# A change to a kernel

A Trainium2 kernel in Tile. Each change is traced through the code before it is run; then its result is given, and at the end why.

## The inputs

From the reference program:

~~~python
kernel_name = 'mk_adj_ffn_d2_adj_256_076f19'
~~~

The reference program's inputs, by name, type and shape:

~~~text
x: float32 [2708, 256]
adj: float32 [2708, 2708]
L0_gnn_weight: float32 [256, 256]
L0_gnn_conv_weight1: float32 [256, 1]
L0_gnn_conv_weight2: float32 [256, 1]
L0_gnn_bias: float32 [256]
L0_ffn_ln1_w: float32 [256]
L0_ffn_ln2_w: float32 [256]
L0_ffn_wq: float32 [256, 256]
L0_ffn_wk: float32 [128, 256]
L0_ffn_wv: float32 [128, 256]
L0_ffn_wo: float32 [256, 256]
L0_ffn_router_w: float32 [8, 256]
L0_ffn_w1: float32 [8, 682, 256]
L0_ffn_w2: float32 [8, 256, 682]
L0_ffn_w3: float32 [8, 682, 256]
L1_gnn_W: float32 [256, 256]
L1_gnn_b: float32 [256]
L1_gnn_S: float32 [512]
L1_ffn_router_w: float32 [8, 256]
L1_ffn_w1: float32 [8, 682, 256]
L1_ffn_w2: float32 [8, 256, 682]
L1_ffn_w3: float32 [8, 682, 256]
~~~

## The kernel

This version passes the check below. Parts that the changes do not touch are left out, as marked.

~~~python
from contextlib import ExitStack, contextmanager
import numpy as np
import concourse.bass as bass
import concourse.tile as tile
from concourse import mybir
from concourse._compat import with_exitstack
from concourse.masks import make_causal_mask, make_identity
F32 = mybir.dt.float32
AF = mybir.ActivationFunctionType
ALU = mybir.AluOpType
AX = mybir.AxisListType
I32 = mybir.dt.int32
# ... lines 13 to 15 left out
PSUM = bass.MemoryType.PSUM
P = 128
# ... lines 18 to 20 left out
NT = (N + P - 1) // P
GW = 512
GROUPS = [(c, min(GW, N - c)) for c in range(0, N, GW)]
NH, NKV, HD = 4, 2, 64
NREP = NH // NKV
HA = HD + 1
NE = 8
HID = 682
NHC = (HID + P - 1) // P
HH = HID // 2
NF = HID // P
REST = HID - NF * P
HIGH = 64
# ... lines 34 to 39 stand in the diff
LATE, LATE_T = ((7, 3), (7, 4)), 10
FLAGS = len(EARLY[0]) + len(EARLY[1]) + 1
CAP = (NT + 1) * P
HALF = NT * P // 2
ROW = 268
NS = (2 * N + NE * (P - 1)) // P
NEG = -1e30
BOUND = 400.0
SLOPE = 0.01
SBOUND = 30.0
WBOUND = 10.0
# ... lines 51 to 57 left out
class Plan:
# ... lines 59 to 66 left out
    def add(self, engine, length, run, needs=(), take=(), give=(), rank=0.0, lands=0.0):
        step = dict(engine=engine, length=length, run=run, needs=[n for n in needs if n is not None],
                    take=take, give=give, rank=rank, lands=lands, end=None)
        self.steps.append(step)
        return step
    def start(self, step, clock):
        at = clock.get(step["engine"], 0.0)
        for n in step["needs"]:
            if n["end"] is None:
# ... lines 76 to 92 left out
    def issue(self, behind=0.0):
        clock, left = {}, list(self.steps)
        while left:
            can = [(at, s) for s in left for at in [self.start(s, clock)] if at is not None]
# ... lines 97 to 106 left out
            for name in step["take"]:
                self.free[name].sort()
                self.free[name].pop(0)
            for name in step["give"]:
                self.free[name].append(step["end"] + self.HOP)
# ... lines 112 to 116 left out
def adj_ffn_kernel(ctx, tc, x, adj, vecs, bias_rows, tab, w_gnn0, w_gnn1, wqkv, wo,
                   r0, r1, w1_0, w3_0, w2_0, w1_1, w3_1, w2_1, out):
    nc = tc.nc
    const = ctx.enter_context(tc.tile_pool(name="const", bufs=1))
    resid = ctx.enter_context(tc.tile_pool(name="resid", bufs=1))
    small = ctx.enter_context(tc.tile_pool(name="small", bufs=4))
# ... lines 123 to 126 left out
    def row_tiles(name):
        with tc.tile_pool(name=name, bufs=2) as pool:
            rowp.append(pool)
            yield
            rowp.pop()
    XR = resid.tile([P, NT, ROW], F32, name="XR")
    nc.gpsimd.memset(XR[:, :, C + 1 + NE:], 0.0)
    wg, wx = [], []
    for i in range(2):
        wx.append(const.tile([P, KC, C + 2 * i], F32, name=f"wg{i}"))
        wg.append(wx[i][:, :, :C])
    vec = const.tile([P, 14], F32, name="vec")
    brow = const.tile([P, 2, C], F32, name="brow")
    rw = [const.tile([P, KC, NE], F32, name=f"rw{i}") for i in range(2)]
    nc.scalar.dma_start(out=wg[0], in_=w_gnn0.rearrange("(k p) c -> p k c", p=P))
    nc.scalar.dma_start(out=vec, in_=vecs)
    def load_rest():
        nc.scalar.dma_start(out=brow.rearrange("p a c -> p (a c)"), in_=bias_rows.to_broadcast([P, 2 * C]))
        for t, r in zip(rw, (r0, r1)):
            nc.scalar.dma_start(out=t, in_=r.rearrange("(k p) e -> p k e", p=P))
# ... lines 147 to 152 stand in the diff
    nc.gpsimd.memset(mhalf, -0.5)
    two_eps = const.tile([P, 2, 2], F32, name="two_eps")
    for i, (a, b) in enumerate(((1.0, 1e-5), (1.0 + 1e-6, 1e-11))):
        nc.gpsimd.memset(two_eps[:, 0, i:i + 1], a)
        nc.gpsimd.memset(two_eps[:, 1, i:i + 1], b)
    rev = const.tile([P, NE], F32, name="rev")
    nc.gpsimd.iota(rev, pattern=[[-1, NE]], base=NE, channel_multiplier=0,
                   allow_small_or_imprecise_dtypes=True)
    def ramp(name, shape, pattern, base=0, mult=0):
        t = const.tile(shape, F32, name=name)
        nc.gpsimd.iota(t, pattern=pattern, base=base, channel_multiplier=mult,
# ... lines 164 to 172 left out
    tail = const.tile([P, 1], F32, name="tail")
    nc.vector.tensor_scalar(tail, pidx, float(rows(NT - 1)), None, ALU.is_lt)
    allones = const.tile([P, P], F32, name="allones")
    nc.gpsimd.memset(allones, 1.0)
    before = ramp("before", [P, P], [[1, P]], 0, -1)
    nc.vector.tensor_scalar(before, before, 0.0, None, ALU.is_gt)
    hsum = const.tile([P, NT + 1, NE], F32, name="hsum")
    nc.vector.memset(hsum, 0.0)
    nc.vector.tensor_copy(hsum[0:1, 0, :], part[0:1])
    hots = const.tile([P, NT, 2, NE], F32, name="hots")
    hot = const.tile([P, NT, NE], F32, name="hot")
    below = const.tile([P, NT, NE], F32, name="below")
    expo = const.tile([P, NT, NE], F32, name="expo")
    second_best = const.tile([P, 2, NT], F32, name="second_best")
    place = const.tile([P, NT, 2], I32, name="place")
    spacer = const.tile([1, 1], F32, name="spacer")
    meansq = const.tile([P, 3, NT], F32, name="meansq")
    rw0 = const.tile([P, KC, NE], F32, name="rwn")
    none = const.tile([P, ROW], F32, name="none")
# ... lines 192 to 215 left out
    def transpose_row(dst, src, r, psum, weight=None):
        pt = psum.tile([P, KC, P], F32, tag="tr", name="pt")
        for k in range(KC):
            nc.tensor.transpose(pt[:, k, :r], src[:r, k * P:(k + 1) * P], ident[:r, :r])
        if weight is None:
# ... lines 221 to 236 left out
    wsb = const.tile([P, KC, P], F32, name="wsb")
    shift = const.tile([P, 1], F32, name="shift")
    wnorm = const.tile([P, 1], F32, name="wnorm")
    def weight_folds(add, pool, tile_, needs, rank):
        fold = small.tile([P, 2, KC], F32, name="fold", bufs=1)
        for w, col in ((wg[0], V_C1), (wg[1], V_SS)):
            v = {}
            def turn(w=w, v=v):
                v["pt"] = tile_().rearrange("p (k i c) -> p k i c", k=KC, i=KC)
                for k in range(KC):
                    for i in range(KC):
                        nc.tensor.transpose(v["pt"][:, k, i, :], w[:, i, k * P:(k + 1) * P], ident)
# ... lines 249 to 284 left out
    def route(add, tiles, ready, copied, cleared, layer, XB, xs, pool, turn_tile, turn_bank, gate_tile, gate_bank, rank):
# ... lines 286 to 325 left out
        def keep(pair):
# ... lines 327 to 408 left out
    def some_blocks(add, layer, blocks, fetched, needs, weights, xs, acc, new, named, rank):
        joins = []
        for k, (e, j, before) in enumerate(blocks):
            v = dict(xt=fetched[k])
            we = weights(e)
            names = dict(named, up=named["up"][k % len(named["up"])])
            def fetch(e=e, j=j, v=v):
                row = e * CAP + j * P
                after_all(nc.sync.dma_start(out=v["xt"], in_=xs[row:row + P, :]), xs)
# ... lines 418 to 421 left out
            def back(v=v):
                v["xT"] = new["xT"]()
                for c in range(KC):
                    to, of = v["xT"][:, c, :], v["pt"][:, c * P:(c + 1) * P]
# ... lines 426 to 429 left out
            def up(part, k=k, v=v, we=we):
                if part == 0:
                    v["up"] = new["up"](k)
                to = v["up"][part]
                if part < 2:
                    ws = [(we[part], n, P) for n in range(NF - 1)]
                else:
                    ws = [(we[0], NF - 1, P), (we[1], NF - 1, P), (we[2], 0, HIGH + REST)]
                for i, (w, n, wide) in enumerate(ws):
                    for c in range(KC):
                        nc.tensor.matmul(to[:wide, i * P:(i + 1) * P], w[:, c, n * P:n * P + wide], v["xT"][:, c, :],
                                         start=(c == 0), stop=(c == KC - 1))
# ... lines 442 to 452 left out
                nc.vector.tensor_tensor(v["hT"][:, :m, :], v["sl"][:, :m, :], b.rearrange("p (n c) -> p n c", c=P), ALU.mult)
                nc.vector.tensor_tensor(v["hT"][:, m, :], v["sl"][:, m, :], rest[:, P:2 * P], ALU.mult)
                nc.vector.tensor_tensor(v["hT"][:REST, NF, :], v["sl"][:REST, NF, :], rest[:REST, 2 * P:3 * P], ALU.mult)
# ... lines 456 to 462 left out
                nc.vector.tensor_scalar(v["ys"], v["y"][:, :C], v["xt"][:, C + 1 + e:C + 2 + e], None, ALU.mult)
# ... lines 464 to 489 left out
    def gnn(X, layer):
        v_src, v_dst = ((V_C1, V_C2), (V_SS, V_SD))[layer]
        w = wg[layer]
        with ExitStack() as s:
            s.enter_context(row_tiles(f"grow{layer}"))
            keep = s.enter_context(tc.tile_pool(name=f"gkeep{layer}", bufs=1))
# ... lines 496 to 504 left out
            with tc.tile_pool(name=f"gprep{layer}", bufs=1) as prep, \
                    tc.tile_pool(name=f"gps{layer}", bufs=2, space=PSUM) as ps:
                xnT = prep.tile([P, KC, N], F32, name="xnT")
                hT = prep.tile([P, KC, N], F32, name="hT")
# ... lines 509 to 550 left out
            with tc.tile_pool(name=f"gwork{layer}", bufs=3) as work, \
                    tc.tile_pool(name=f"gpt{layer}", bufs=4) as ptp, \
                    tc.tile_pool(name=f"gps2{layer}", bufs=3, space=PSUM) as ps, \
                    tc.tile_pool(name=f"gpo{layer}", bufs=2, space=PSUM) as pso:
# ... lines 555 to 615 left out
                nxt = softmax_row(0, ahead[0])
                for t in range(NT):
# ... lines 618 to 620 left out
                    if t + 1 < NT:
                        nxt = softmax_row(t + 1, ahead[t + 1])
# ... lines 623 to 635 left out
    def first(X, XB, norms, tops, hd, mb, xs, acc, arena, load_weights):
        W2 = NREP * P
        NQK = (NH + NKV) * HD
        with ExitStack() as s:
            ap = s.enter_context(tc.tile_pool(name="attn", bufs=1))
            af = s.enter_context(tc.tile_pool(name="af", bufs=2))
            adjp = s.enter_context(tc.tile_pool(name="adjf", bufs=3))
            ab = s.enter_context(tc.tile_pool(name="ab", bufs=2))
# ... lines 644 to 706 left out
            def project(t0):
# ... lines 708 to 727 left out
                def back():
                    v["xT"] = ab.tile([P, 2, NREP, P], F32, tag="yT", name="xTt").rearrange("p a b c -> p (a b) c")
# ... lines 730 to 768 left out
            def tile_in(t):
# ... lines 770 to 793 left out
                def fetch():
                    nc.gpsimd.indirect_dma_start(
                        out=xt, out_offset=None, in_=hd[:, :],
                        in_offset=bass.IndirectOffsetOnAxis(ap=v["ix"][:r, 0:1].bitcast(I32), axis=0),
                        compute_op=ALU.add)
# ... lines 799 to 813 left out
                    v["hT"] = af.tile([P, KC, P], F32, tag="hT", name="hTt", bufs=3)
# ... lines 815 to 838 left out
                def keep():
# ... lines 840 to 1016 left out
            early_blocks(add, 0, scored + weights, sent,
                         lambda e: weights_at(arena[:, e * WE:(e + 1) * WE]), xs[0], acc,
                         dict(mm=mm_tile, xT=lambda: af.tile([P, KC, P], F32, tag="hT", name="xTs", bufs=3),
                              up=up_banks, sl=chunks, hT=chunks,
                              ys=lambda: af.tile([P, C], F32, tag="xg", name="ys", bufs=3)),
# ... lines 1022 to 1031 left out
    def attention_any(X, XB):
        with ExitStack() as s:
            s.enter_context(row_tiles("arow"))
            ap = s.enter_context(tc.tile_pool(name="attn", bufs=1))
# ... lines 1036 to 1051 left out
            with tc.tile_pool(name="af", bufs=2) as af, \
                    tc.tile_pool(name="afp", bufs=1, space=PSUM) as afp, \
                    tc.tile_pool(name="afs", bufs=3, space=PSUM) as afs:
                tb = af.tile([P, NT, 2 * HD], F32, name="tb", bufs=1)
                nc.scalar.dma_start(out=tb, in_=tab.rearrange("p (t d) -> p t d", t=NT))
                wq_sb = af.tile([P, KC, 2 * C], F32, name="wq_sb", bufs=1)
                nc.scalar.dma_start(out=wq_sb, in_=wqkv.rearrange("(k p) d -> p k d", p=P))
                def front(t):
# ... lines 1060 to 1063 left out
                    hT = af.tile([P, KC, P], F32, tag="hT", name="hTt")
# ... lines 1065 to 1078 left out
                    for i in range(NH):
                        nc.tensor.transpose(pqT[:, i, :r], qk[:r, i, :], ident[:r, :r])
                    nc.scalar.copy(qT[:, t, :, :r], pqT[:, :, :r])
                    pkT = afp.tile([HA, NKV, P], F32, tag="pkT", name="pkT")
                    for i in range(NKV):
                        nc.tensor.transpose(pkT[:, i, :r], qk[:r, NH + i, :], ident[:r, :r])
                    nc.scalar.copy(kT[:, :, t * P:t * P + r], pkT[:, :, :r])
                def row_max(t):
# ... lines 1087 to 1090 left out
                    for i in range(NH):
                        for n, (c0, wd) in enumerate(chunks):
# ... lines 1093 to 1102 left out
                    for i in range(NH):
                        nc.tensor.transpose(pm[:, i, :r], nm[:r, i:i + 1], ident[:r, :r])
# ... lines 1105 to 1110 left out
            with tc.tile_pool(name="ab", bufs=2) as ab, \
                    tc.tile_pool(name="abe", bufs=4) as abe, \
                    tc.tile_pool(name="abs", bufs=3, space=PSUM) as abs_, \
                    tc.tile_pool(name="abo", bufs=2, space=PSUM) as abo, \
                    tc.tile_pool(name="abm", bufs=1, space=PSUM) as abm:
                W2 = NREP * P
                for t0 in range(0, NT, 2):
                    yT = ab.tile([HA, NKV, 2, NREP, P], F32, tag="yT", name="yT")
                    for g in range(NKV):
# ... lines 1120 to 1125 left out
                        for sb in range(nb):
# ... lines 1127 to 1140 left out
                            if last is not None:
# ... lines 1142 to 1158 left out
                        nc.vector.tensor_tensor(XB[:r, t, :], pw[:r], XB[:r, t, :], ALU.add)
                        nc.gpsimd.tensor_tensor(out=X[:r, t, :], in0=X[:r, t, :], in1=XB[:r, t, :], op=ALU.add)
    def second(X, XB, xs0, x1, x2, sd, mb, xs, arena, load_weights):
        groups = [range(i, min(i + GI, NT)) for i in range(0, NT, GI)]
        F = C + 1
        with ExitStack() as s:
            keep = s.enter_context(tc.tile_pool(name="skeep", bufs=1))
            work = s.enter_context(tc.tile_pool(name="swork", bufs=3))
            maskp = s.enter_context(tc.tile_pool(name="smask", bufs=1))
            pso = s.enter_context(tc.tile_pool(name="spo", bufs=GI, space=PSUM))
            psm = s.enter_context(tc.tile_pool(name="spm", bufs=2, space=PSUM))
# ... lines 1170 to 1177 stand in the diff
            assert side[0] == "mk0" and GI // 2 * NT * P <= 2 * WE
            by_tile = mks[0].rearrange("p j i -> p (j i)").rearrange("p (i j c) -> p i j c", i=GI, j=NT)
            plan = Plan(mm=2, mv=4, xn=3, xT=3, E=3, PT=3, po=GI, mk0=1, mk1=1, z=2, rT=1)
            add = plan.add
            made, normed, got = [], [], []
            def prepare(t):
                r = rows(t)
                v = {}
                rank = t / 2 - 5.0
                bank = "po" if t < 8 else "mm"
# ... lines 1188 to 1198 left out
                def turn():
                    v["pt"] = pt = (pso if bank == "po" else psm).tile([P, 4, P], F32, tag=bank, name="pt")
                    for k in range(KC):
                        nc.tensor.transpose(pt[:, k, :r], v["xn"][:r, k * P:(k + 1) * P], ident[:r, :r])
                def back():
                    v["xT"] = work.tile([P, KC, P], F32, tag="xT", name="xTs")
                    nc.scalar.copy(v["xT"][:, :, :r], v["pt"][:, :KC, :r])
                def times():
                    v["pn"] = pn = psm.tile([P, 4 * P], F32, tag="mm", name="pn")
                    for k in range(KC):
                        nc.tensor.matmul(pn[:r, :C + 2], v["xT"][:, k, :r], wx[1][:, k, :],
                                         start=(k == 0), stop=(k == KC - 1))
                    for k in range(KC):
                        nc.tensor.matmul(pn[:, 3 * P:3 * P + r], wsb[:, k, :], v["xT"][:, k, :r],
# ... lines 1213 to 1224 left out
                a = add("ACT", 0.4, back, [a], take=["xT"], give=[bank], rank=rank)
                a = add("PE", 1.3, times, [a], take=["mm"], give=["xT"], rank=rank)
                b = add("DVE", 0.3, parts, [a], rank=rank)
                made.append(add("ACT", 0.9, features, [a, b], give=["mm"], rank=rank))
# ... lines 1229 to 1232 left out
            new = dict(mm=bank, xT=lambda: work.tile([P, KC, P], F32, tag="xT", name="xTs"),
                       up=lambda k: [pso.tile([P, 4 * P], F32, tag="po", name="up") for _ in range(3)],
                       sl=chunks("E"), hT=chunks("PT"), ys=lambda: work.tile([P, C], F32, tag="xn", name="ys"))
            named = dict(mm="mm", xT="xT", up=[["po"] * 3], sl="E", hT="PT", ys="xn")
            loads, late, ends = [], [], (2, 7, LATE_T, NT - 1)
            for a, b in zip((0,) + ends, ends):
                loads.append(add("SP", 0.45 * (b - a), lambda a=a, b=b: nc.sync.dma_start(
                    out=X[:, a:b, :], in_=x1[a * P:b * P, :].rearrange("(t p) c -> p t c", p=P)),
                    late, rank=-9.0, lands=12.5 if a == 0 else 11.0 if a < LATE_T else 7.0))
                if b == LATE_T:
                    late = some_blocks(add, 0, [(*b, []) for b in LATE], [XR[:, k, :] for k in range(len(LATE))], [],
# ... lines 1244 to 1246 left out
            loads.append(add("SP", 0.5, lambda: nc.sync.dma_start(
                out=X[:rows(NT - 1), NT - 1, :], in_=x1[(NT - 1) * P:N, :]), late, rank=-9.0, lands=2.0))
            numbered = add("POOL", 0.3, lambda: nc.gpsimd.iota(
                XR[:, :, C:C + 1].bitcast(I32), pattern=[[P, NT], [0, 1]], base=0, channel_multiplier=1), late, rank=-5.0)
            for t in range(NT):
                prepare(t)
            def aggregate(g, tiles):
# ... lines 1254 to 1265 left out
                if g == 0:
                    a = add("SP", 2.8 * GI // 2, lambda: masks_by_tile(0), loads[:3], take=[side[g]], rank=-8.0, lands=2.0)
                    got.append(add("SP", 2.8 * GI // 2, lambda: masks_by_tile(1), [a] + late, rank=-8.0, lands=2.0))
                else:
                    got.append(add("SP", 2.8 * len(tiles), masks, got[-1:], take=[side[g]], rank=rank, lands=2.0))
# ... lines 1271 to 1274 left out
                def mask(j):
# ... lines 1276 to 1280 left out
                    if j in tiles:
                        a = (j - tiles[0]) * P
                        d = by_tile[:q, j, j, :] if g == 0 else v["mk"][:q, j, a:a + q]
                        nc.vector.tensor_tensor(d, d, identb[:q, :q], ALU.max)
# ... lines 1285 to 1412 left out
    def places(pool, ps, hot1, hot2):
# ... lines 1414 to 1424 left out
        while step < NT:
            nxt = pool.tile([P, NT, NE], F32, tag="run", name="run", bufs=2)
# ... lines 1427 to 1442 left out
    def slots(keep, pool, cnt):
# ... lines 1444 to 1473 left out
        tab = keep.tile([P, 2, NS], I32, name="stab")
# ... lines 1475 to 1496 left out
    def experts(layer, XB, w1, w3, w2, xs, acc):
        with ExitStack() as s:
            keep = s.enter_context(tc.tile_pool(name=f"ekeep{layer}", bufs=1))
            w1s = keep.tile([P, NE, KC, HID], F32, name="w1s")
            w3s = keep.tile([P, NE, KC, HID], F32, name="w3s")
            w2s = keep.tile([P, NE, NHC, C], F32, name="w2s")
            cut = (NHC - 1) * P
            for e in range(NE):
                nc.sync.dma_start(out=w1s[:, e], in_=w1[:, e, :].rearrange("(k p) h -> p k h", p=P))
                nc.sync.dma_start(out=w3s[:, e], in_=w3[:, e, :].rearrange("(k p) h -> p k h", p=P))
                nc.sync.dma_start(out=w2s[:, e, :NHC - 1, :],
                                  in_=w2[e, :cut, :].rearrange("(k p) c -> p k c", p=P))
                nc.sync.dma_start(out=w2s[:HID - cut, e, NHC - 1, :], in_=w2[e, cut:, :])
            with row_tiles(f"rrow{layer}"), tc.tile_pool(name=f"route{layer}", bufs=1) as rp, \
                    tc.tile_pool(name=f"fps{layer}", bufs=2, space=PSUM) as ps:
                nc.gpsimd.iota(XR[:, :, C:C + 1].bitcast(I32), pattern=[[P, NT], [0, 1]], base=0,
                               channel_multiplier=1)
                pg = ps.tile([P, NT, NE], F32, tag="pg", name="pg", bufs=1)
                for t in range(NT):
                    if layer == 0:
                        rmsnorm(XR[:, t, :C], XB[:, t, :], P)
                    xT = row_tile([P, KC, P], "xT", "xT")
                    transpose_row(xT, XR[:, t, :], P, ps, V_LN2 if layer == 0 else None)
                    for k in range(KC):
                        nc.tensor.matmul(pg[:, t, :], xT[:, k, :], rw[layer][:, k, :],
# ... lines 1522 to 1525 left out
                nc.vector.tensor_copy(XR[:, :, C + 1:C + 1 + NE], g)
                pos, cnt = places(rp, ps, hot1, hot2)
                for t in range(NT):
                    r = rows(t)
                    for p in pos:
                        scatter(xs, p[:r, t:t + 1], XR[:r, t, :])
                fill(rp, cnt, xs)
                tab, own = slots(keep, rp, cnt)
            with tc.tile_pool(name=f"slot{layer}", bufs=2) as sp, \
                    tc.tile_pool(name=f"fpu{layer}", bufs=2, space=PSUM) as pu, \
                    tc.tile_pool(name=f"fpt{layer}", bufs=1, space=PSUM) as pt_:
                def fetch(k):
                    row = nc.values_load(tab[0:1, 1, k:k + 1], engines=[SP], min_val=0,
                                         max_val=NE * CAP - P,
                                         skip_runtime_bounds_check_because="the table is clamped")
                    xt = sp.tile([P, ROW], F32, tag="xt", name="xt", bufs=4)
                    after_all(nc.sync.dma_start(out=xt, in_=xs[bass.ds(row, P), :]), xs)
                    return xt
                def front(k, xt):
                    gk = sp.tile([P, 1], F32, tag="gk", name="gk", bufs=4)
                    gj = sp.tile([P, NE], F32, tag="gj", name="gj")
                    nc.vector.scalar_tensor_tensor(gj, own[:, k, :], 1.0, xt[:, C + 1:C + 1 + NE],
                                                   ALU.mult, ALU.mult, accum_out=gk)
                    xT = sp.tile([P, KC, P], F32, tag="xT", name="xTs")
                    transpose_row(xT, xt, P, pt_, V_LN2 if layer == 0 else None)
                    return xT, gk, xt[:, C:C + 1].bitcast(I32)
                def up(h, w, xT, hid):
                    a, b = h * HH, (h + 1) * HH
                    pp = []
                    for i, wi in enumerate((w1s, w3s)):
                        p = pu.tile([P, HH], F32, tag=f"p{i}", name="pup")
                        for c in range(KC):
                            nc.tensor.matmul(p, xT[:, c, :], wi[:, bass.ds(w, 1), c, a:b],
                                             start=(c == 0), stop=(c == KC - 1))
                        pp.append(p)
                    sl = sp.tile([P, HH], F32, tag="sl", name="sl")
                    nc.scalar.activation(sl, pp[0], AF.Silu)
                    nc.vector.tensor_tensor(hid[:, a:b], sl, pp[1], ALU.mult)
                def turn(hid):
                    hT = sp.tile([P, NHC, P], F32, tag="hT", name="hT")
                    for g in range(2):
                        pt = pt_.tile([P, 3, P], F32, tag="ph", name="ph", bufs=2)
                        for i in range(3):
                            n = 3 * g + i
                            nc.tensor.transpose(pt[:hid_rows(n), i, :], hid[:, n * P:n * P + hid_rows(n)], ident)
                        if g:
                            nc.scalar.copy(hT[:, 3:5, :], pt[:, 0:2, :])
                            nc.scalar.copy(hT[:HID - cut, 5, :], pt[:HID - cut, 2, :])
# ... lines 1574 to 1576 left out
                def down(w, hT, gk, idx):
                    y = pt_.tile([P, C], F32, tag="y", name="y")
                    for n in range(NHC):
                        q = hid_rows(n)
                        nc.tensor.matmul(y, hT[:q, n, :], w2s[:q, bass.ds(w, 1), n, :],
                                         start=(n == 0), stop=(n == NHC - 1))
                    ys = sp.tile([P, C], F32, tag="ys", name="ys", bufs=3)
                    nc.vector.tensor_scalar(ys, y, gk, None, ALU.mult)
                    nc.gpsimd.indirect_dma_start(
                        out=acc[:, :], out_offset=bass.IndirectOffsetOnAxis(ap=idx, axis=0),
                        in_=ys, in_offset=None, compute_op=ALU.add)
                xt = [fetch(k) for k in range(2)]
                nxt = front(0, xt[0])
                last = None
                for k in range(NS):
                    if k + 2 < NS:
                        xt.append(fetch(k + 2))
                    w = nc.values_load(tab[0:1, 0, k:k + 1], engines=[PE], min_val=0, max_val=NE - 1,
                                       skip_runtime_bounds_check_because="the table is clamped")
                    xT, gk, idx = nxt
                    hid = sp.tile([P, HID], F32, tag="hid", name="hid")
                    up(0, w, xT, hid)
                    hT = turn(last[1]) if last is not None else None
                    up(1, w, xT, hid)
                    if k + 1 < NS:
                        nxt = front(k + 1, xt[k + 1])
                    if last is not None:
                        down(last[0], hT, *last[2:])
                    last = (w, hid, gk, idx)
                hT = turn(last[1])
                down(last[0], hT, *last[2:])
    def clear(xs, e):
        at, n = e * CAP + LEAST, MOST + HALF_B - LEAST
        nc.sync.dma_start(out=xs[at:at + n, :].rearrange("(b p) c -> p b c", p=P),
                          in_=none.unsqueeze(1).to_broadcast([P, n // P, ROW]))
    WE = 2 * KC * NF * P + KC * (HIGH + REST) + NHC * C
    def weights_at(room):
        cut = NF * P
        out, at = [], 0
        for k, n in ((KC, cut), (KC, cut), (KC, HIGH + REST), (NHC, C)):
            out.append(room[:, at:at + k * n].rearrange("p (k n) -> p k n", k=k))
            at += k * n
        return out
    def load_expert(room, w1, w3, w2, e, used=False):
        cut = NF * P
        a, b, c, d = weights_at(room)
        if not used:
            nc.gpsimd.memset(c, 0.0)
            nc.gpsimd.memset(d[:, NF, :], 0.0)
        if isinstance(e, int):
            w1v, w3v = (w[:, e, :].rearrange("(k p) h -> p k h", p=P) for w in (w1, w3))
            w2v = w2[e]
        else:
            w1v, w3v = (w[:, bass.ds(e, 1), :].rearrange("(k p) o h -> p k (o h)", p=P) for w in (w1, w3))
            w2v = w2[bass.ds(e, 1)].rearrange("o h c -> (o h) c")
        nc.sync.dma_start(out=a, in_=w1v[:, :, :cut])
        nc.sync.dma_start(out=b, in_=w3v[:, :, :cut])
# ... lines 1634 to 1658 stand in the diff
                                after_all(nc.sync.dma_start(out=xt[h * HALF_B:(h + 1) * HALF_B, :],
                                                            in_=xs[bass.ds(row, HALF_B), :]), xs)
                        else:
                            row = e * CAP + j * P
                            after_all(nc.sync.dma_start(out=xt, in_=xs[row:row + P, :]), xs)
                        xts.append(xt)
                    return xts
                def register(of, top):
                    return nc.values_load(of, engines=[SP], min_val=0, max_val=top,
                                          skip_runtime_bounds_check_because="the table is clamped")
                def front(xts):
                    B = len(xts)
                    pt = pt_.tile([P, KC, 2, P], F32, tag="tr", name="pt")
                    xT = sp.tile([P, KC, 2, P], F32, tag="xT", name="xTs", bufs=3)
                    for b, xt in enumerate(xts):
                        for c in range(KC):
                            nc.tensor.transpose(pt[:, c, b, :], xt[:, c * P:(c + 1) * P], ident)
                    if layer == 1:
                        nc.scalar.copy(xT[:, :, :B, :], pt[:, :, :B, :])
                    else:
                        for c in range(KC):
# ... lines 1680 to 1688 stand in the diff
                        else:
                            parts = [(w[2], HIGH + REST)]
                        for i, (wn, to) in enumerate(parts):
                            for c in range(KC):
                                nc.tensor.matmul(pp[:to, i, :B, :], wn[:, c, :], xT[:, c, :B, :],
                                                 start=(c == 0), stop=(c == KC - 1))
                        sl = sp.tile([P, 2, P], F32, tag="sl", name="sl", bufs=3)
                        if n < NF:
                            nc.scalar.activation(sl[:, :B, :], pp[:, 0, :B, :], AF.Silu)
# ... lines 1698 to 1716 stand in the diff
                        add_rows(acc, yw, xt[:, C:C + 1], layer)
                halves = [slice(h * HALF_B, (h + 1) * HALF_B) for h in range(2)]
                def up_halves(w, xT, xt, pair):
                    big, gate, both = (pu.tile([P, 2 * C], F32, tag="pp", name="pup") for _ in range(3))
                    cut = (NF - 1) * P
                    for to, at, i, a, b in ((big, 0, 0, 0, cut), (both, 0, 0, cut, cut + P), (both, P, 1, cut, cut + P),
                                            (both, 2 * P, 2, 0, HIGH + REST), (gate, 0, 1, 0, cut)):
                        for c in range(KC):
                            for q, wh in zip(halves, w):
                                nc.tensor.matmul(to[q, at:at + b - a], xT[:, c, 0, q], wh[i][:, c, a:b],
                                                 start=(c == 0), stop=(c == KC - 1))
                    hid = sp.tile([P, NHC * P], F32, tag="hid", name="hid")
                    m, end = 2 * P, NF * P
                    nc.scalar.activation(hid[:, :cut], big, AF.Silu)
                    nc.scalar.activation(hid[:, cut:end], both[:, :P], AF.Silu)
                    nc.scalar.activation(hid[:, end:HID], both[:, m + HIGH:m + HIGH + REST], AF.Silu)
                    nc.vector.tensor_tensor(hid[:, cut:end], hid[:, cut:end], both[:, P:m], ALU.mult)
                    nc.vector.tensor_tensor(hid[:, end:HID], hid[:, end:HID], both[:, m:m + REST], ALU.mult)
                    nc.vector.tensor_tensor(hid[:, :cut], hid[:, :cut], gate, ALU.mult)
                    gj = sp.tile([P, NE], F32, tag="gj", name="gj")
                    gk = sp.tile([P, 1], F32, tag="gk", name="gk")
                    nc.vector.scalar_tensor_tensor(gj, own[:, pair, :], 1.0, xt[:, C + 1:C + 1 + NE],
                                                   ALU.mult, ALU.mult, accum_out=gk)
                    return hid, gk
                def turn_halves(k, hid):
                    hT = hTs[k % len(hTs)]
                    for n0, n1 in ((0, 4), (4, NHC)):
                        pt = pu.tile([P, 4, P], F32, tag="pp", name="pth")
                        for n in range(n0, n1):
                            q = hid_rows(n)
                            nc.tensor.transpose(pt[:q, n - n0, :], hid[:, n * P:n * P + q], ident)
                        if n1 < NHC:
                            nc.scalar.copy(hT[:, n0:n1, 0, :], pt)
                        else:
                            nc.vector.tensor_copy(hT[:, n0:NF, 0, :], pt[:, :NF - n0, :])
                            nc.vector.tensor_copy(hT[:REST, NF, 0, :], pt[:REST, NF - n0, :])
                    return hT
                def down_halves(w, hT, xt, gk):
                    y = bank()
                    for n in range(NHC):
                        for q, wh in zip(halves, w):
                            nc.tensor.matmul(y[q, :], hT[:, n, 0, q], wh[3][:, n, :], start=(n == 0), stop=(n == NHC - 1))
                    yw = sp.tile([P, C], F32, tag="ys", name="ys", bufs=4)
                    nc.vector.tensor_scalar(yw, y, gk, None, ALU.mult)
                    upper = sp.tile([P, 1], F32, tag="upper", name="upper")
# ... lines 1762 to 1764 left out
                def table():
                    tt, red = nc.vector.tensor_tensor, nc.vector.tensor_reduce
                    few = MORE
                    full = keep.tile([P, NE, few], F32, name="mfull")
                    nc.vector.tensor_scalar(full, counts[:, layer, :].unsqueeze(2).to_broadcast([P, NE, few]),
                                            float(-NB * P), 1.0 / HALF_B, ALU.add, ALU.mult)
                    tt(full, full, sidx[:, :few].unsqueeze(1).to_broadcast([P, NE, few]), ALU.is_gt)
                    nb = keep.tile([P, NE], F32, name="mnb")
                    red(nb, full, AX.X, ALU.add)
                    lower = keep.tile([P, NE, NE], F32, name="mlower")
                    tt(lower, nb.unsqueeze(1).to_broadcast([P, NE, NE]), upto, ALU.mult)
                    incl = keep.tile([P, NE], F32, name="mincl")
                    red(incl, lower, AX.X, ALU.add)
                    nc.vector.tensor_copy(halves_used[:, layer:layer + 1], incl[:, NE - 1:])
                    past = keep.tile([P, few, NE - 1], F32, name="mpast")
                    tt(past, incl[:, :NE - 1].unsqueeze(1).to_broadcast([P, few, NE - 1]),
                       sidx[:, :few].unsqueeze(2).to_broadcast([P, few, NE - 1]), ALU.is_le)
                    ex, j = (keep.tile([P, few], F32, name=f"mx{i}") for i in range(2))
                    red(ex, past, AX.X, ALU.add)
                    tt(past, past, nb[:, :NE - 1].unsqueeze(1).to_broadcast([P, few, NE - 1]), ALU.mult)
                    red(j, past, AX.X, ALU.add)
                    tt(j, sidx[:, :few], j, ALU.subtract)
                    nc.vector.tensor_scalar(j, j, float(HALF_B), float(NB * P), ALU.mult, ALU.add)
                    nc.vector.scalar_tensor_tensor(j, ex, float(CAP), j, ALU.mult, ALU.add)
                    nc.vector.tensor_scalar(j, j, float((NE - 1) * CAP + MOST), None, ALU.min)
                    for h, q in enumerate(halves):
                        tt(own[q], ex[q, h::2].unsqueeze(2).to_broadcast([HALF_B, few // 2, NE]),
                           eidx[q].unsqueeze(1).to_broadcast([HALF_B, few // 2, NE]), ALU.is_equal)
                    nc.vector.tensor_copy(tab[:, 0, :], ex)
                    nc.vector.tensor_copy(tab[:, 1, :], j)
                own = keep.tile([P, MORE // 2, NE], F32, name="mown")
                tab = keep.tile([P, 2, MORE], I32, name="mtab")
                pc = bank()
                nc.tensor.matmul(pc[:, :NE], allones, hsum[:, NT, :], start=True, stop=True)
                nc.vector.tensor_tensor(counts[:, layer, :], pc[:, :NE], part, ALU.subtract)
                done = [b[:2] for b in EARLY[layer]] + list(() if layer else LATE)
                units = []
                for e in range(NE):
                    left = [(e, j) for j in range(NB) if (e, j) not in done]
# ... lines 1804 to 1826 stand in the diff
                        if layer == 0:
                            tests.append((LATE[0][0], LATE_T, LATE[0][1] * P, ALU.is_gt))
                        for i, (e_, t, places, test) in enumerate(tests):
                            nc.tensor.matmul(pc[:, i:i + 1], allones, hsum[:, t, e_:e_ + 1], start=True, stop=True)
                            to = i + layer * (FLAGS - len(EARLY[1]))
                            nc.vector.tensor_scalar(missed[:, to:to + 1], pc[:, i:i + 1], float(e_ * CAP + places), None, test)
                    if layer == 1 and unit[0] == (3, 0):
                        raise_flag(keep, lambda name: bank())
# ... lines 1835 to 1848 stand in the diff
                        f(*args)
                for f, *args in downs[len(units)]:
                    f(*args)
    dram = ctx.enter_context(tc.tile_pool(name="dram", bufs=1, space=bass.MemoryType.DRAM))
    def network_any():
        xs = [dram.tile([NE * CAP, ROW], F32, name=f"xsa{i}") for i in range(2)]
        acc = [dram.tile([N + P, C], F32, name=f"acca{i}") for i in range(2)]
        XB = XR[:, :, :C]
        for layer in range(2):
            with tc.tile_pool(name=f"xa{layer}", bufs=1) as xp:
                X = new_x(xp, layer)
                load_x(X, acc[0] if layer else x)
                if layer == 0:
                    nc.gpsimd.memset(XR[:, NT - 1, :], 0.0)
# ... lines 1863 to 1872 left out
    def network(norms, tops, hd, mb, sd):
        xs = [dram.tile([NE * CAP, ROW], F32, name=f"xs{i}") for i in range(2)]
        acc = [dram.tile([N + P, C], F32, name="acc0")]
        XB = XR[:, :, :C]
        ws = (w1_0, w3_0, w2_0), (w1_1, w3_1, w2_1)
        nc.gpsimd.memset(XR[:, NT - 1, :], 0.0)
        nc.gpsimd.iota(XR[:, :, C:C + 1].bitcast(I32), pattern=[[P, NT], [0, 1]], base=0, channel_multiplier=1)
        with tc.tile_pool(name="arena", bufs=1) as ar:
            arena = ar.tile([P, 2 * WE], F32, name="arena")
            def load_weights(layer):
                return lambda e: load_expert(arena[:, e * WE:(e + 1) * WE], *ws[layer], e)
            with tc.tile_pool(name="x0", bufs=1) as xp:
                first(new_x(xp, 0), XB, norms, tops, hd, mb, xs, acc[0], arena, load_weights(0))
            experts_blocks(0, *ws[0], xs[0], acc[0], arena)
            with tc.tile_pool(name="x1", bufs=1) as xp:
# ... lines 1888 to 1905 left out
    def raise_flag(fp, bank):
# ... lines 1907 to 1915 left out
        nc.vector.tensor_scalar(bad[:, 3, 1:3], halves_used, float(MORE), None, ALU.is_gt)
# ... lines 1917 to 1936 left out
    again = nc.values_load(flag[0:1, 0:1], min_val=0, max_val=8 * P * NT,
                           skip_runtime_bounds_check_because="a count of 8 * P * NT flags")
    with tc.If(again > 0):
        network_any()
def _rope_table():
# ... lines 1942 to 1944 left out
    tab = np.concatenate([c, c, -s, s], axis=1).astype(np.float32)
    return np.ascontiguousarray(tab.reshape(NT, P, 2 * HD).transpose(1, 0, 2).reshape(P, -1))
def kernel(**inputs):
# ... lines 1948 to 1953 left out
    arrays = {
# ... lines 1955 to 1960 left out
        "tab": _rope_table(),
# ... lines 1962 to 1968 left out
    for i in range(2):
        for n in ("w1", "w3"):
# ... lines 1971 to 1981 left out
~~~

## The check

Each version is built for the chip and then run in the instruction-level simulator with its race detector on. The run must end, and the outputs must be finite and agree with the reference within bounds. A version can fail by a data race, a semaphore race, a deadlock, NaN or inf, wrong values, a read of memory that it has not written, or a refusal by the build. The simulator fills memory that was never written with NaN and refuses most reads of bytes that still belong to an earlier tile. Tile gives a tile its slot at its first write; tiles of one tag take their slots in the order in which the code first writes them, while other ready work may be reordered; a deadlock over slots is found when the kernel is built.

## Change 1, to the kernel above

~~~diff
--- before.py
+++ after.py
@@ -34,6 +34,7 @@
 GI = 6
 NB = 5
 HALF_B = 64
+AHEAD = 5
 MORE = 10
 LEAST, MOST = 512, 960
 EARLY = ((0, 0, 12), (0, 1, 12), (0, 2, 18)), ((0, 0, 12), (0, 1, 12), (0, 2, 18), (1, 0, 12))
@@ -147,6 +148,8 @@
         nc.scalar.dma_start(out=wg[1], in_=w_gnn1.rearrange("(k p) c -> p k c", p=P))
     ident = const.tile([P, P], F32, name="ident")
     make_identity(nc, ident)
+    identb = const.tile([P, P], BF16, name="identb")
+    nc.vector.tensor_copy(identb, ident)
     offdiag = const.tile([P, P], F32, name="offdiag")
     nc.vector.tensor_scalar(offdiag, ident, -1.0, 1.0, ALU.mult, ALU.add)
     mhalf = const.tile([P, GI], F32, name="mhalf")
@@ -1170,8 +1173,6 @@
             hb = keep.tile([P, NT, F], F32, name="hb")
             sb = keep.tile([P, N], F32, name="sb")
             dcol = keep.tile([P, NT], F32, name="dcol")
-            identb = keep.tile([P, P], BF16, name="identb")
-            nc.vector.tensor_copy(identb, ident)
             mks = [arena[:, :NT * GI * P // 2].bitcast(BF16).rearrange("p (j i) -> p j i", j=NT),
                    maskp.tile([P, NT, GI * P], BF16, name="mk")]
             side = [f"mk{(len(groups) - 1 - g + 1) % 2}" for g in range(len(groups))]
@@ -1634,25 +1635,26 @@
         nc.sync.dma_start(out=c[:, :, :REST], in_=w3v[:, :, cut:])
         nc.sync.dma_start(out=c[:, :, HIGH:], in_=w1v[:, :, cut:])
         nc.sync.dma_start(out=d[:, :NF, :], in_=w2v[:cut, :].rearrange("(k p) c -> p k c", p=P))
-        for q in (0, HIGH):
-            nc.sync.dma_start(out=d[q:q + REST, NF, :], in_=w2v[cut:, :])
+        nc.sync.dma_start(out=d[:REST, NF, :], in_=w2v[cut:, :])
     def experts_blocks(layer, w1, w3, w2, xs, acc, arena):
         with ExitStack() as s:
+            sp = s.enter_context(tc.tile_pool(name=f"slot{layer}", bufs=2))
+            hTs = [sp.tile([P, NHC, 2, P], F32, name=f"hT{i}", bufs=1) for i in range(3)]
+            for hT in hTs:
+                nc.vector.memset(hT[:, NF, :, :], 0.0)
             keep = s.enter_context(tc.tile_pool(name=f"bkeep{layer}", bufs=1))
-            hTs = [keep.tile([P, NHC, 2, P], F32, name=f"hT{i}") for i in range(3)]
-            for hT in hTs:
-                nc.gpsimd.memset(hT[:, NF, :, :], 0.0)
             rooms = [arena[:, :WE], arena[:, WE:], keep.tile([P, WE], F32, name="room")]
             more_rooms = [keep.tile([P, WE], F32, name=f"more{i}") for i in range(2)]
-            with tc.tile_pool(name=f"slot{layer}", bufs=2) as sp, \
-                    tc.tile_pool(name=f"bpu{layer}", bufs=5, space=PSUM) as pu, \
+            ring = [XR[:, t, :] for t in range(AHEAD, NT)]
+            with tc.tile_pool(name=f"bpu{layer}", bufs=5, space=PSUM) as pu, \
                     tc.tile_pool(name=f"bpt{layer}", bufs=1, space=PSUM) as pt_:
                 def bank():
                     return pt_.tile([P, 2 * C], F32, tag="y", name="y", bufs=2)[:, :C]
                 def fetch(unit):
                     xts = []
                     for e, j in unit:
-                        xt = sp.tile([P, ROW], F32, tag="xt", name="xt", bufs=9)
+                        xt = ring.pop(0)
+                        ring.append(xt)
                         if e is None:
                             for h in range(2):
                                 row = register(tab[0:1, 1, j + h:j + h + 1], NE * CAP - HALF_B)
@@ -1680,9 +1682,11 @@
                             nc.scalar.activation(xT[:, c, :B, :], pt[:, c, :B, :], AF.Copy,
                                                  scale=vec[:, V_LN2 + c:V_LN2 + c + 1])
                     return xT
-                def up(k, w, xT, B):
+                def up(k, w, xT, B, between):
                     hT = hTs[k % len(hTs)]
                     for n in range(NHC):
+                        if n == NHC // 2:
+                            between()
                         pp = pu.tile([P, 2, 2, P], F32, tag="pp", name="pup")
                         if n < NF:
                             parts = [(w[i][:, :, n * P:(n + 1) * P], P) for i in range(2)]
@@ -1698,19 +1702,13 @@
                             nc.vector.tensor_tensor(hT[:, n, :B, :], sl[:, :B, :], pp[:, 1, :B, :], ALU.mult)
                         else:
                             nc.scalar.activation(sl[:REST, :B, :], pp[HIGH:HIGH + REST, 0, :B, :], AF.Silu)
-                            for b in range(B):
-                                q = HIGH * b
-                                nc.vector.tensor_tensor(hT[q:q + REST, n, b, :], sl[:REST, b, :],
-                                                        pp[:REST, 0, b, :], ALU.mult)
+                            nc.vector.tensor_tensor(hT[:REST, n, :B, :], sl[:REST, :B, :], pp[:REST, 0, :B, :], ALU.mult)
                     return hT
                 def down(e, w, hT, xts):
                     ys = [bank() for _ in xts]
                     for b, y in enumerate(ys):
-                        for n in range(NF):
-                            nc.tensor.matmul(y, hT[:, n, b, :], w[3][:, n, :], start=(n == 0), stop=False)
-                    for b, y in enumerate(ys):
-                        part_ = slice(HIGH * b, HIGH * (b + 1)) if len(ys) > 1 else slice(0, P)
-                        nc.tensor.matmul(y, hT[part_, NF, b, :], w[3][part_, NF, :], start=False, stop=True)
+                        for n in range(NHC):
+                            nc.tensor.matmul(y, hT[:, n, b, :], w[3][:, n, :], start=(n == 0), stop=(n == NHC - 1))
                     for y, xt in zip(ys, xts):
                         yw = sp.tile([P, C], F32, tag="ys", name="ys", bufs=4)
                         nc.vector.tensor_scalar(yw, y, xt[:, C + 1 + e:C + 2 + e], None, ALU.mult)
@@ -1804,23 +1802,24 @@
                     if 2 <= e < 2 + MORE // 2:
                         units.append([(None, 2 * (e - 2))])
                     units += [left[i:i + 2] for i in range(0, len(left), 2)]
-                xt = [fetch(u) for u in units[:2]]
+                xt = [fetch(u) for u in units[:3]]
+                table()
                 nxt = [front(x) for x in xt[:2]]
                 asked, more_asked = 1, 0
-                turns, downs = {}, {}
+                waiting, downs = [], {}
                 for k, unit in enumerate(units):
                     e = unit[0][0]
+                    if more_asked < MORE and (k == 1 or k > 1 and units[k - 2][0][0] is None):
+                        for room in more_rooms:
+                            load_expert(room, w1, w3, w2, register(tab[0:1, 0, more_asked:more_asked + 1], NE - 1), more_asked > 1)
+                            more_asked += 1
                     if k == 0 or e is not None and e + 2 < NE and asked < e + 2 and units[k - 1][0][0] == e:
                         asked += 1
                         load_expert(rooms[asked % 3], w1, w3, w2, asked, asked > 2)
-                    if k == 1:
-                        table()
-                    if k == 2 or k > 2 and units[k - 3][0][0] is None and more_asked < MORE:
-                        for room in more_rooms:
-                            load_expert(room, w1, w3, w2, register(tab[0:1, 0, more_asked:more_asked + 1], NE - 1), more_asked > 1)
-                            more_asked += 1
-                    if k + 2 < len(units):
-                        xt.append(fetch(units[k + 2]))
+                    if k == 0:
+                        xt += [fetch(u) for u in units[3:AHEAD]]
+                    if k + AHEAD < len(units):
+                        xt.append(fetch(units[k + AHEAD]))
                     if unit[0] == (2, 2):
                         pc = bank()
                         tests = [(e, t, (j + 1) * P, ALU.is_lt) for e, j, t in EARLY[layer]]
@@ -1835,14 +1834,15 @@
                     if e is None:
                         we = [weights_at(room) for room in more_rooms]
                         hid, gk = up_halves(we, nxt[k], xt[k][0], unit[0][1] // 2)
-                        turns[k + 1] = (k, hid, we, xt[k][0], gk)
+                        waiting.append((k, hid, we, xt[k][0], gk))
                     else:
+                        def between():
+                            while waiting:
+                                of, hid, wm, x, gk = waiting.pop()
+                                downs.setdefault(k, []).append((down_halves, wm, turn_halves(of, hid), x, gk))
                         we = weights_at(rooms[e % 3])
-                        hT = up(k, we, nxt[k], len(unit))
+                        hT = up(k, we, nxt[k], len(unit), between)
                         downs.setdefault(k + 1, []).append((down, e, we, hT, xt[k]))
-                    if k in turns:
-                        of, hid, we, x, gk = turns[k]
-                        downs.setdefault(k + 1, []).append((down_halves, we, turn_halves(of, hid), x, gk))
                     if k + 2 < len(units):
                         nxt.append(front(xt[k + 2]))
                     for f, *args in downs.get(k, ()):
~~~

### Trace

1. The hunks, in order.
- `AHEAD = 5`: a new constant.
- `identb` (bf16, [P, P]) moves from `skeep` in `second` to `const`.
- `load_expert`: rows `w2v[cut:]` land only at `d[:REST, NF, :]`, no copy at partition 64.
- `experts_blocks`: `slot{layer}` opens first and holds `hTs`; their memset moves to VectorE; tag `xt` (bufs=9) is replaced by `ring`, slices of `XR`.
- `up` gains `between()` at `n == 3`; the last chunk is written at `hT[:REST, n, :B, :]`.
- `down`: one chain of six matmuls per block.
- Main loop: deeper fetch, `table()` before the loop, `more_rooms` loads from `k == 1`, `waiting` instead of `turns`.

2. Constants. NHC = 6, NF = 5, REST = 682 − 640 = 42, NB = 5, MORE = 10. The name and `ROW = 268 = C + 1 + NE + 3` give C = 256, KC = 2. N is in left-out lines. The `EARLY` entries carry a tile index 18 and `hsum` has NT + 1 rows, so NT ≥ 18 and the ring holds at least 13 slices. The assert `GI // 2 * NT * P <= 2 * WE` with WE = 2560 + 212 + 1536 = 4308 gives NT ≤ 22.

3. `identb`. It is written by `tensor_copy(identb, ident)` after `make_identity` and read in `mask(j)`. It costs 256 bytes per partition, now also during `first`, whose space total cannot be formed from the printed lines. In `experts_blocks` the nine `xt` buffers go (9 × 1072 = 9648 bytes), so that phase shrinks.

4. The last hidden chunk. `parts = [(w[2], HIGH + REST)]` puts w3 in partitions 0..41 and w1 in 64..105. `sl[:REST]` takes Silu of 64..105, and the product goes to `hT[:42, 5, :B, :]`. One input is SBUF and one PSUM, both from partition 0, which is legal on VectorE. Does `down`, contracting over all 128 partitions, pick up junk? `hT[42:, 5]` is zero from `nc.vector.memset(hT[:, NF, :, :], 0.0)`, and `turn_halves` also writes only `[:REST]`. `d[42:, NF]` is zero from `memset(d[:, NF, :], 0.0)` when `not used`. Later loads touch only `d[:REST, NF]`, so both sides stay zero. For `used=True` on the arena rooms in layer 1, experts 0 and 1 were loaded by `load_weights`, which uses `used=False`. The lines of `some_blocks` that read `d[:, NF]` are left out, but the product there goes to `hT[:REST, NF]` only. The sum is unchanged.

5. PSUM in `down`. Each `bank()` is [P, 512] fp32, a full bank, tag `y`, bufs=2. Block 0 runs `start=(n == 0)` through n = 5, then block 1 in the other bank. No two groups share a bank. The old row tiles at partitions 0 and 64 are gone.

6. Units, layer 0. `done` = (0,0), (0,1), (0,2), (7,3), (7,4). k0 = e0 [(0,3),(0,4)]; k1–3 = e1; k4 = None(0); k5–7 = e2; k8 = None(2); k9–11 = e3; k12 = None(4); k16 = None(6); k20 = None(8); k21–23 = e6; k24–25 = e7. Layer 1: k0 = e0, k1–2 = e1, k3 = None(0), then every fourth unit up to k19.

7. Ring reuse. At iteration k, `fetch(units[k + 5])` is traced while `down` of unit k − 1 is still ahead in the same iteration. Live units are k − 1 .. k + 5, seven of them. Does a fetch overwrite a slice before its last traced read? Block counts in layer 0 are 2, 2,2,1, 1, 2,2,1, 1, 2,2,1, 1 and so on. The window k0..k6 sums 2+2+2+1+1+2+2 = 12. The steady window 2,2,1,1,2,2,1 sums 11. In layer 1, k0..k6 is 2,2,2,1,2,2,1 = 12. A None unit is read until `down_halves` at k + 1, the same span. With 12 ≤ 13 no slice is refilled early, and later refills follow their reads by Tile's write-after-read edge on `XR`.

8. Does the ring destroy something still needed in `XR`? The ring covers tiles 5..NT − 1. The residual goes on through `acc`, and `second` reloads `X` from `x1` and renumbers with `iota(XR[:, :, C:C + 1])`. The pad columns receive pad columns of `xs` rows, which are zeros from `XR` or `none`. The late blocks use `XR[:, 0..1]`, outside the ring. Tile NT − 1 was zeroed once in `network`; its rows past `rows(NT - 1)` now hold finite token data. In `first` and `attention_any` the printed readers slice `[:r]`, and the lines of `route` that might read all rows are left out. `network_any` repeats `memset(XR[:, NT - 1, :], 0.0)`. The scatters that read `XR` as source precede the fetches by tracked dependence.

9. `table()` position. It reads `counts` (written just above from `pc`) and writes `tab` and `own`. The first three fetches in both layers are static units. The first None fetch (layer 0 k4, layer 1 k3) falls in `units[3:AHEAD]` at k = 0, after `table()`. The first `register(tab[0:1, 0, ...])` is at k = 1, so every read of `tab` follows its write.

10. `more_rooms`. Pair 0 loads at k = 1 with `more_asked > 1` false, so both rooms are zeroed. For None unit m, `up_halves` reads at m; `between()` at m + 1 appends `down_halves` to `downs[m + 1]`, which runs at the end of that same iteration. The reload fires when `units[k - 2]` is None, at k = m + 2, after that read. Layer 0 loads at k = 1, 6, 10, 14, 18 serve m = 4, 8, 12, 16, 20; at k = 22 `more_asked == MORE` stops it. Every None unit is followed by a unit of expert e, so `waiting` is emptied. Inside `between`, `hid`, `gk`, `x` are locals, and the closure's `k` is the current one.

11. `hTs` rotation. At m + 1, `up` writes `hTs[(m+1) % 3]`, `turn_halves` writes `hTs[m % 3]`. The previous user of `hTs[m % 3]` is unit m − 3, read by `down` at m − 2. Unit m − 1 was read at m. Unit m + 3 rewrites it at m + 3, after `down_halves` at m + 1. Each use stays clear of the others.

12. Slots of tag `pp` (bufs=5). At m + 1: three `pp` tiles, two `pth`, three more `pp`. Each is released by ScalarE or VectorE reads that depend on its own matmuls or transposes and on work traced earlier. `hid` (bufs=2) was finished at m. `gk` has one live tile. No release waits on a later allocation. Banks stay at 5 + 1 + 2 = 8.

13. `rooms`. The loading condition is untouched and only follows the `more_rooms` block. Expert e + 1 loads at e's second unit into the room of e − 2, whose last `down` ran earlier.

14. SP queue. A fetch that waits on readers of its ring slice waits on work traced earlier, and Tile orders the queue accordingly. The register loads wait on VectorE's `table()`, which needs nothing behind them on SP.

15. Weighing. No printed line yields a certain fault. The riskiest new access is the refill of a ring slice in `XR`, closed by `ring = [XR[:, t, :] for t in range(AHEAD, NT)]` holding at least 13 slices against 12 live. What remains possible is stale rows in tile NT − 1 or space in `first`, both in left-out lines. The version should pass.

Verdict before the run: it passes the check (chance of passing: 80 in 100).

### Result

The version passed the check.

## Why change 1 passed

A near version read memory that it had not written, or went out of bounds:

~~~text
RuntimeError: Attempt to read data for sbuf tensor mtab_4009 (id: 697) accessed memory that's potentially conflicting with
  - qk_2947 (line 835, id: 573)
~~~

From that version to this one:

~~~diff
--- before.py
+++ after.py
@@ -1804,4 +1804,5 @@
                     units += [left[i:i + 2] for i in range(0, len(left), 2)]
                 xt = [fetch(u) for u in units[:3]]
+                table()
                 nxt = [front(x) for x in xt[:2]]
                 asked, more_asked = 1, 0
@@ -1810,6 +1811,4 @@
                     e = unit[0][0]
                     if more_asked < MORE and (k == 1 or k > 1 and units[k - 2][0][0] is None):
-                        if k == 1:
-                            table()
                         for room in more_rooms:
                             load_expert(room, w1, w3, w2, register(tab[0:1, 0, more_asked:more_asked + 1], NE - 1), more_asked > 1)
~~~

The riskiest place is the first read of `tab` (tile `mtab`), which only `table()` writes. `fetch` reads it for a unit with `e is None`, through `register(tab[0:1, 1, j + h:j + h + 1], ...)`. With `AHEAD = 5`, `xt += [fetch(u) for u in units[3:AHEAD]]` runs at `k == 0` and includes the first such unit: index 4 in layer 0, index 3 in layer 1. The `table()` call before the loop puts the write ahead of that read.

The near version called `table()` only under `if k == 1:`, so the read at `k == 0` was traced first. Tile orders a read only after writes traced earlier, and the checker refuses most reads of bytes that still belong to an earlier tile. Hence the message: `mtab_4009` conflicting with `qk_2947`. The message names no instruction; the reader is likely layer 0's register load for unit 4.

The kernel before the change also called `table()` at `k == 1`. It was protected by fetching only `units[k + 2]`, placed below that call: unit 3 at `k == 1`, unit 4 at `k == 2`.

On a chip (not run), a stale value would become a row offset into `xs` with the bounds check skipped.

The trace in hindsight. Step 9 decided it: it placed the first `None` fetch at k = 0, after `table()`. Step 7's counts of 12, 11 and 12 recount correctly.

Step 13 is false: "Expert e + 1 loads at e's second unit into the room of e − 2". With `asked = 2` after k = 0, e = 1 loads expert 3, so expert e + 2 goes into the room of e − 1, whose last `down` was traced earlier; the conclusion stands.

Steps 2, 3, 4 and 8 rested on inferred C and NT or on left-out lines. The pass settles space in `first` and, for these inputs in the simulator, the stale rows of tile NT − 1.

To carry over. When a change deepens a prefetch, list the units fetched in the prologue and first trips, and check that every table a fetch reads its address from is written earlier in trace order, in each layer.
